# A change to a kernel

A Trainium2 kernel in Tile. Each change is traced through the code before it is run; then its result is given, and at the end why.

## The inputs

The reference program's inputs, by name, type and shape:

~~~text
x: float32 [1, 256, 64, 64]
L0_conv_Wq: float32 [256, 256]
L0_conv_Wk: float32 [256, 256]
L0_conv_Wv: float32 [256, 256]
L0_conv_Wout: float32 [256, 768]
L0_conv_bout: float32 [256]
L1_conv_w_in: float32 [256, 256]
L1_conv_b_in: float32 [256]
L1_conv_dw_w: float32 [256, 1, 3, 3]
L1_conv_dw_b: float32 [256]
L1_conv_ln_g: float32 [256]
L1_conv_ln_b: float32 [256]
L1_conv_w_off: float32 [256, 144]
L1_conv_b_off: float32 [144]
L1_conv_w_mask: float32 [256, 72]
L1_conv_b_mask: float32 [72]
L1_conv_w_out: float32 [256, 256]
L1_conv_b_out: float32 [256]
L1_conv_bn_g: float32 [256]
L1_conv_bn_b: float32 [256]
L1_conv_bn_mean: float32 [256]
L1_conv_bn_var: float32 [256]
L2_attn_wq_w: float32 [256, 256]
L2_attn_wq_b: float32 [256]
L2_attn_wk_w: float32 [256, 256]
L2_attn_wk_b: float32 [256]
L2_attn_wv_w: float32 [256, 256]
L2_attn_wv_b: float32 [256]
L2_attn_wo_w: float32 [256, 256]
L2_attn_wo_b: float32 [256]
L2_attn_wg_w: float32 [1, 1024]
L2_attn_wg_b: float32 [1]
L2_attn_kv_norm_scale: float32 [1, 8, 1, 32, 32]
L2_attn_qk_norm_scale: float32 [1, 8, 1]
L2_ffn_router_w: float32 [8, 256]
L2_ffn_w1: float32 [8, 256, 256]
L2_ffn_b1: float32 [8, 256]
L2_ffn_w2: float32 [8, 256, 256]
L2_ffn_b2: float32 [8, 256]
L3_attn_Wq: float32 [256, 256]
L3_attn_bq: float32 [256]
L3_attn_Wk: float32 [256, 256]
L3_attn_bk: float32 [256]
L3_attn_Wv: float32 [256, 256]
L3_attn_bv: float32 [256]
L3_ffn_Wg: float32 [256, 8]
L3_ffn_bg: float32 [8]
L3_ffn_W1: float32 [8, 256, 1024]
L3_ffn_b1: float32 [8, 1024]
L3_ffn_W2: float32 [8, 1024, 256]
L3_ffn_b2: float32 [8, 256]
~~~

## The kernel

This version passes the check below. Parts that the changes do not touch are left out, as marked.

~~~python
from contextlib import ExitStack
import numpy as np
import concourse.bass as bass
import concourse.tile as tile
from concourse import mybir
from concourse.masks import make_identity
F32 = mybir.dt.float32
BF16 = mybir.dt.bfloat16
I32 = mybir.dt.int32
AF = mybir.ActivationFunctionType
ALU = mybir.AluOpType
AX = mybir.AxisListType
PSUM = bass.MemoryType.PSUM
DRAM = bass.MemoryType.DRAM
P = 128
C = 256
HW = 64
N = HW * HW
NT = N // P
NB = 512
NBLK = N // NB
TPB = NB // P
NH = 8
D = C // NH
NE = 8
PT = 9
GP = NH * PT
PADW = HW + 2
HH = HW // 2
HROWS = HH + 2
VW = HW + 4
WINS = (64, 32, 16)
TR, TCOL = 8, 16
# ... lines 34 to 44 stand in the diff
NPP = _at
PR = {}
_at = 0
for _name, _n in [
    ("b_omp", 3 * GP), ("b_in", C),
    ("b_qkv2", 3 * C), ("qk_scale", NH), ("wg_b", 1), ("wo_b", C),
    ("bv3", C), ("bg3", NE),
    ("ln_g", C), ("ln_b", C), ("b_om", 3 * GP),
]:
    PR[_name] = slice(_at, _at + _n)
    _at += _n
NPR = _at
def bc(ap, axis, n):
    ap = ap.unsqueeze(axis)
    shape = list(ap.shape)
    shape[axis] = n
    return ap.to_broadcast(shape)
class Net:
    def __init__(self, tc, A):
        self.tc, self.nc, self.A = tc, tc.nc, A
        self.w = {}
        self.r = {}
    def constants(self, pool):
        nc = self.nc
        self.ident = pool.tile([P, P], F32, tag="ident", name="ident")
        make_identity(nc, self.ident)
        self.ones_row = pool.tile([1, P], F32, tag="ones_row", name="ones_row")
        nc.gpsimd.memset(self.ones_row, 1.0)
        self.one = pool.tile([P, 1], F32, tag="one", name="one")
        nc.gpsimd.memset(self.one, 1.0)
        self.ones_col = self.one
# ... lines 76 to 79 left out
        nc.gpsimd.affine_select(out=self.grp, in_=self.grp, pattern=[[-8, 16], [0, 8]], base=0,
                                channel_multiplier=1, compare_op=ALU.is_ge, fill=0.0)
        nc.gpsimd.affine_select(out=self.grp, in_=self.grp, pattern=[[8, 16], [0, 8]], base=7,
                                channel_multiplier=-1, compare_op=ALU.is_ge, fill=0.0)
        self.pp = pool.tile([P, NPP], F32, tag="pp", name="pp")
        nc.sync.dma_start(out=self.pp, in_=self.A["pp"])
    def weights(self, pool, names):
        for i, name in enumerate(names):
            src = self.A[name].rearrange("(k p) n -> p k n", p=P)
            w = pool.tile(list(src.shape), F32, tag=name, name=name)
# ... lines 90 to 92 left out
    def rows(self, pool, first, last):
        lo, hi = PR[first].start, PR[last].stop
        pr = pool.tile([P, hi - lo], F32, tag=f"pr_{first}", name="pr")
        self.nc.scalar.dma_start(out=pr, in_=self.A["pr"][lo:hi].partition_broadcast(P))
        for name, at in PR.items():
            if lo <= at.start and at.stop <= hi:
                self.r[name] = pr[:, at.start - lo : at.stop - lo]
    def par(self, name, i=0, n=1):
        at = PP[name].start + i
        return self.pp[:, at : at + n]
    def row(self, name):
        return self.r[name]
    def mm(self, out, pairs):
        for i, (lhsT, rhs) in enumerate(pairs):
            self.nc.tensor.matmul(out, lhsT, rhs, start=(i == 0), stop=(i == len(pairs) - 1))
# ... lines 108 to 116 left out
        with tc.tile_pool(name="gn", bufs=1) as pool:
# ... lines 118 to 129 left out
        with tc.tile_pool(name="gn_ps", bufs=1, space=PSUM) as ps:
# ... lines 131 to 142 left out
    def layer_norm(self, pool, x, out, eps):
        nc = self.nc
        n = x.shape[1]
        st = pool.tile([P, n, 6], F32, tag="ln_st", name="ln_st")
        mv = pool.tile([P, n, 2], F32, tag="ln_mv", name="ln_mv")
        for i in range(n):
            nc.vector.bn_stats(st[:, i, :], x[:, i, :])
            nc.vector.bn_aggr(mv[:, i, :], st[:, i, :])
        r = self.rstd(pool, mv[:, :, 1], eps, "ln_rstd")
        for i in range(n):
            nc.vector.tensor_scalar(out[:, i, :], x[:, i, :], mv[:, i, 0:1], r[:, i : i + 1], ALU.subtract, ALU.mult)
    def to_channels(self, ps_pool, tag, src, dst):
        nc = self.nc
        for k in range(2):
            ps = ps_pool.tile([P, NB], F32, tag=tag, name="tr_ps")
            for i in range(TPB):
                nc.tensor.transpose(ps[:, i * P : (i + 1) * P], src[:, i, k * P : (k + 1) * P], self.ident)
            if k == 0:
                nc.scalar.copy(dst[:, k, :], ps)
            else:
                nc.vector.tensor_copy(dst[:, k, :], ps)
    def consts0(self, pool):
# ... lines 165 to 167 left out
        for h in range(4):
            flat = self.head_at[h * D : (h + 1) * D].rearrange("p a b -> p (a b)")
# ... lines 170 to 173 left out
    def masks0(self, pool, tmp):
        nc = self.nc
        it_i = tmp.tile([P, 1], I32, tag="it_i", name="m_it")
        nc.gpsimd.iota(it_i, pattern=[[0, 1]], base=0, channel_multiplier=1)
        pos = {}
# ... lines 179 to 194 left out
        for ws in WINS:
            nr, ncol = WROWS[ws], WCOLS[ws]
            rows = tmp.tile([P, 3, TR], F32, tag="rows", name="m_rows")
            cols = tmp.tile([P, 2 * ncol + 1, TCOL], F32, tag="cols", name="m_cols")
# ... lines 199 to 207 left out
    def layer0(self, xc, x, xd, done):
        nc, tc = self.nc, self.tc
        mom = self.mom
        with tc.tile_pool(name="l0", bufs=1) as pool:
# ... lines 212 to 214 left out
            S = [pool.tile([P, NT, D], F32, tag=f"S{hf}", name=f"l0_S{hf}") for hf in range(2)]
# ... lines 216 to 220 left out
            with tc.tile_pool(name="l0m", bufs=1) as tmp:
                M = self.masks0(pool, tmp)
            self.consts0(pool)
            with tc.tile_pool(name="l0y", bufs=1) as ypool:
# ... lines 225 to 229 left out
                with (
                    tc.tile_pool(name="l0g", bufs=1) as gpool,
# ... lines 232 to 256 left out
    def project0(self, hf, y, q, k, v, S, wp, ps):
        nc, w = self.nc, self.w
        for dst, base in ((q, 0), (k, C)):
            cols = slice(base + hf * P, base + hf * P + P)
# ... lines 261 to 264 left out
        cols = slice(hf * 2 * P, (hf + 1) * 2 * P)
        for nb in range(NBLK):
            ts = slice(nb * TPB, (nb + 1) * TPB)
            kt4 = wp.tile([P, TPB, P], F32, tag="kt", name="l0_kt")
# ... lines 269 to 285 left out
            p = ps.tile([P, TPB, P], F32, tag="S", name="l0_S_ps", bufs=1)
            for i in range(TPB):
                self.mm(p[:, i, :], [(kt4[:, i, :], v[:, nb * TPB + i, :])])
            for h in range(4):
                hp = slice(h * D, (h + 1) * D)
                (nc.scalar.copy if h % 2 else nc.vector.tensor_copy)(S[hp, ts, :], p[hp, :, hp])
    def norms0(self, q, k, rec, ypool, wp, ps):
# ... lines 293 to 307 left out
        for i in range(NBLK):
            for wi, ws in enumerate(WINS):
# ... lines 310 to 320 left out
                flat = lambda a: a.rearrange("p r x -> p (r x)")
# ... lines 322 to 336 left out
    def half0(self, hf, q, k, v, S, rec, sel, M, bd, x, xd, st, wp, ps):
# ... lines 338 to 343 left out
        add = lambda o, a: nc.gpsimd.tensor_tensor(o, o, a, ALU.add)
# ... lines 345 to 354 left out
        def states(wi, fsum, i, tiles):
            b = bd[wi][i % 2]
            for h in range(4):
                hp = slice(h * D, (h + 1) * D)
# ... lines 359 to 487 left out
        xs = wp.tile([P, 2, NB], F32, tag="xs", name="l0_xs", bufs=1)
        cols = slice(I * NB, (I + 1) * NB)
# ... lines 490 to 516 left out
    def layer1(self, t, xd):
        nc, tc = self.nc, self.tc
        with tc.tile_pool(name="l1", bufs=1) as pool:
# ... lines 520 to 524 left out
            with tc.tile_pool(name="l1g", bufs=3) as gpool:
                mean, r = self.group_scale(gpool, self.mom)
                for i in range(NBLK):
                    xs = gpool.tile([P, 2, TR, HW], F32, tag="xs", name="l1_xs")
# ... lines 529 to 550 left out
        zero = pool.tile([P, 2 * C], F32, tag="zero", name="zero")
        nc.gpsimd.memset(zero, 0.0)
        for at in (0, VW - 2):
# ... lines 554 to 696 left out
                sl = wp.tile([P, 2, 2, HW], F32, tag="sl", name="sl")
# ... lines 698 to 732 left out
                        ps = ps_t.tile([P, 2, C], F32, tag="ps", name="pt_ps")
# ... lines 734 to 748 left out
        with tc.tile_pool(name="l1a_tok", bufs=4, space=PSUM) as ps:
            self.to_tokens(ps, "ps", xc, t)
    def deform(self, xc, ypad, table, pool):
# ... lines 752 to 763 left out
        base = pool.tile([P, 2, T4, GP], F32, tag="base", name="base")
        nc.vector.tensor_copy(base, base_i.rearrange("p c t g q -> p c t (g q)"))
        g_i = pool.tile([P, NH, PT], I32, tag="g_i", name="g_i")
        nc.gpsimd.iota(g_i, pattern=[[1, NH], [0, PT]], base=0, channel_multiplier=0)
# ... lines 768 to 770 left out
        with (
            tc.tile_pool(name="l1aw", bufs=1) as wp,
            tc.tile_pool(name="l1ag", bufs=2) as gpool,
# ... lines 774 to 795 left out
                pos = wp.tile([P, 2, T4, GP], F32, tag="pos", name="pos")
# ... lines 797 to 810 left out
                at = wp.tile([P, T4, GP], F32, tag="at", name="at")
# ... lines 812 to 851 left out
                    sl = wp.tile([P, NB], F32, tag="sl", name="sl", bufs=2)
# ... lines 853 to 865 left out
    def store(self, t, out):
        nc = self.nc
        with (
            self.tc.tile_pool(name="st", bufs=3) as pool,
            self.tc.tile_pool(name="st_ps", bufs=2, space=PSUM) as ps_pool,
# ... lines 871 to 877 left out
        with tc.tile_pool(name="a2", bufs=1) as pool:
# ... lines 879 to 910 left out
        nc, A = self.nc, self.A
# ... lines 912 to 926 left out
        nc.gpsimd.affine_select(out=tri, in_=tri, pattern=[[1, P]], base=0, channel_multiplier=-1,
                                compare_op=ALU.is_ge, fill=0.0)
        return tri
    def attn2_project(self, b, t, A, wg_bd, wp, ps):
        nc, w = self.nc, self.w
        tiles = slice(b * TPB, (b + 1) * TPB)
        pairs = slice(2 * b, 2 * b + 2)
        heads = lambda x: x.rearrange("p t (h d) -> p t h d", d=D)
        of = lambda nm: A[nm].rearrange("p a s h -> p s a h")[:, pairs]
# ... lines 936 to 938 left out
        nT = wp.tile([P, 2, NB], F32, tag="nT", name="a2_nT", bufs=1)
        self.to_channels(ps, "a", n, nT)
        for i in range(TPB):
            ti = b * TPB + i
# ... lines 943 to 978 left out
    def attn2_fac(self, A):
        nc, tc = self.nc, self.tc
        NS, L = NT // 2, 2 * P
# ... lines 982 to 984 left out
        ):
            seg = pool.tile([P, NS], F32, tag="seg", name="a2_seg")
            hot = pool.tile([P, NH], F32, tag="hot", name="a2_hot")
# ... lines 988 to 1017 left out
            ends = pool.tile([P, 4], F32, tag="ends", name="a2_ends")
            nc.vector.tensor_reduce(ends[:, 0:1], g, AX.X, ALU.add)
            nc.vector.tensor_reduce(ends[:, 1:2], s, AX.X, ALU.max)
            one = self.one
# ... lines 1022 to 1054 left out
    def attn2_sum(self, t, A, ked, ones_bd, wp, ps):
# ... lines 1056 to 1058 left out
        before = None
        for u in range(NT // 2):
# ... lines 1061 to 1072 left out
            for pair in range(2):
                s = ps.tile([P, 2, 2, 2, P], F32, tag="s", name="a2_s", bufs=2)
                for m in range(2):
                    for j in range(2):
                        for i in range(2):
                            hp = slice((2 * pair + i) * D, (2 * pair + i + 1) * D)
# ... lines 1079 to 1084 left out
            first = True
            for j in range(2):
                ti = 2 * u + j
                for m in range(2):
                    if before is not None:
                        nc.tensor.matmul(c[:, m, j, :], before[:, m, :], qT[:, m, j, :], start=first, stop=False)
                        first = False
# ... lines 1092 to 1099 left out
                    nxt = wp.tile([P, 2, P], F32, tag="before", name="a2_before", bufs=3)
                    nc.vector.tensor_mul(nxt, state, ones_bd)
                for m in range(2):
                    for h in range(4):
                        hp = slice(h * D, (h + 1) * D)
                        nc.tensor.matmul(c[hp, m, j, :], k[:, j, m * P + h * D : m * P + (h + 1) * D], sms[h // 2][:, h % 2, m, j, :],
                                         start=(before is None and m == 0), stop=(j == 1 and m == 1))
                if before is None:
                    first = False
                before = nxt
            cT = wp.tile([P, 2, 2, P], F32, tag="cT", name="a2_cT")
# ... lines 1111 to 1116 left out
    def attn2_any(self, t):
        nc, tc, w = self.nc, self.tc, self.w
        with tc.tile_pool(name="a2", bufs=1) as pool:
# ... lines 1120 to 1128 left out
            ):
                for b in range(NBLK):
                    tiles = slice(b * TPB, (b + 1) * TPB)
                    cv = ctxt[:, tiles, :].rearrange("p t (h e) -> p (t h) e", e=D)
                    nc.vector.tensor_mul(cv, cv, bc(fac[:, tiles, :].rearrange("p t h -> p (t h)"), 2, D))
                    cT = wp.tile([P, 2, NB], F32, tag="cT", name="cT")
                    self.to_channels(ps, "tr", ctxt[:, tiles, :], cT)
# ... lines 1136 to 1141 left out
    def attn2_chunks(self, t, ctxt, sim, gate):
        nc, tc, w, A = self.nc, self.tc, self.w, self.A
# ... lines 1144 to 1148 left out
        ):
# ... lines 1150 to 1157 left out
            for b in range(NBLK):
                tiles = slice(b * TPB, (b + 1) * TPB)
                n = wp.tile([P, TPB, C], F32, tag="n", name="a2_n", bufs=1)
                self.layer_norm(wp, t[:, tiles, :], n, 1e-5)
                nT = wp.tile([P, 2, NB], F32, tag="nT", name="a2_nT", bufs=1)
# ... lines 1163 to 1201 left out
                for i in range(TPB):
                    before = wp.tile([P, 2, P], F32, tag="before", name="a2_before")
# ... lines 1204 to 1210 left out
                    for m in range(2):
                        self.mm(p[:, m, :], [(v[:, i, m * P : (m + 1) * P], k[:, i, m * P : (m + 1) * P])])
                    nc.vector.tensor_add(state, state, p)
                    own = wp.tile([P, NH, D], F32, tag="own", name="a2_own")
                    for h in range(NH):
                        hs = slice(h * D, (h + 1) * D)
# ... lines 1217 to 1220 left out
                        for j in range(2):
                            self.mm(z_ps[:, j * NB : (j + 1) * NB], [(tri, zf[:, j * NB : (j + 1) * NB])])
# ... lines 1223 to 1225 left out
                        nc.vector.tensor_reduce(own[:, h, :], z, AX.X, ALU.add)
                    nc.vector.tensor_add(c, c, own.rearrange("p h e -> p (h e)"))
    def attn2_scans(self, sim, gate, fac):
        nc, tc = self.nc, self.tc
        with (
            tc.tile_pool(name="a2s", bufs=1) as pool,
            tc.tile_pool(name="a2s_ps", bufs=2, space=PSUM) as ps,
        ):
            rows = []
            for nm, src in (("simT", sim), ("gateT", gate)):
                dst = pool.tile([NH, N], F32, tag=nm, name=nm)
                for b in range(NBLK):
                    p = ps.tile([NH, NB], F32, tag="tr", name="a2s_tr")
                    for i in range(TPB):
                        nc.tensor.transpose(p[:, i * P : (i + 1) * P], src[:, b * TPB + i, :], self.ident)
                    nc.scalar.copy(dst[:, b * NB : (b + 1) * NB], p)
                rows.append(dst)
            s, g = rows
            one = pool.tile([NH, 1], F32, tag="one", name="a2s_one")
            nc.vector.memset(one, 1.0)
            gs = pool.tile([NH, N], F32, tag="gs", name="a2s_gs")
            nc.vector.tensor_tensor_scan(gs, one.to_broadcast([NH, N]), g, 0.0, ALU.mult, ALU.add)
            nc.vector.tensor_scalar_add(gs, gs, 1e-5)
            mx = pool.tile([NH, N], F32, tag="mx", name="a2s_mx")
            nc.vector.tensor_tensor_scan(mx, s, s, -3.4e38, ALU.max, ALU.max)
# ... lines 1251 to 1253 left out
            nc.vector.tensor_sub(decay[:, 1:], mx[:, : N - 1], mx[:, 1:])
            nc.scalar.activation(s, s, AF.Exp)
            nc.scalar.activation(decay, decay, AF.Exp)
            tot = mx
            nc.vector.tensor_tensor_scan(tot, decay, s, 0.0, ALU.mult, ALU.add)
            nc.vector.tensor_scalar_add(tot, tot, 1e-5)
            nc.vector.reciprocal(tot, tot)
            nc.vector.tensor_mul(s, s, tot)
            nc.scalar.activation(s, s, AF.Silu)
            nc.vector.reciprocal(gs, gs)
            nc.vector.scalar_tensor_tensor(s, s, 1.0, gs, ALU.add, ALU.mult)
            p = ps.tile([P, NT, NH], F32, tag="back", name="a2s_back", bufs=1)
# ... lines 1266 to 1368 stand in the diff
        with tc.tile_pool(name="a3", bufs=1) as pool:
            nT = pool.tile([P, 2, N], F32, tag="nT", name="a3_nT")
            kT = pool.tile([P, 2, N], F32, tag="kT", name="a3_kT")
            v = pool.tile([P, NT, C + 1], F32, tag="v", name="a3_v")
            nc.gpsimd.memset(v[:, :, C : C + 1], 1.0)
            big = pool.tile([P, 2, 2, NBLK], F32, tag="big", name="a3_big")
            with (
                tc.tile_pool(name="a3n", bufs=2) as wp,
                tc.tile_pool(name="a3n_ps", bufs=2, space=PSUM) as ps,
            ):
                for b in range(NBLK):
                    cols = slice(b * NB, (b + 1) * NB)
                    n = wp.tile([P, TPB, C], F32, tag="n", name="a3_n")
                    self.layer_norm(wp, t[:, b * TPB : (b + 1) * TPB, :], n, 1e-5)
                    self.to_channels(ps, "tr", n, nT[:, :, cols])
                    for m in range(2):
                        p = ps.tile([P, NB], F32, tag="k", name="a3_k_ps")
                        self.mm(p, [(wq[:, kt, C + m * P : C + (m + 1) * P], nT[:, kt, cols]) for kt in range(2)])
                        nc.scalar.activation(kT[:, m, cols], p, AF.Identity, bias=self.par("bk3", m))
                    nc.vector.tensor_reduce(big[:, 1, :, b : b + 1], kT[:, :, cols], AX.X, ALU.max, apply_absolute_value=True)
                    for i in range(TPB):
                        ti = b * TPB + i
                        p = ps.tile([P, C], F32, tag="v", name="a3_v_ps")
                        self.mm(p, [(nT[:, kt, ti * P : (ti + 1) * P], wq[:, kt, 2 * C :]) for kt in range(2)])
                        nc.vector.tensor_add(v[:, ti, :C], p, self.row("bv3"))
            with (
                tc.tile_pool(name="a3w", bufs=2) as wp,
                tc.tile_pool(name="a3_ps", bufs=1, space=PSUM) as ps,
            ):
                for b in range(NBLK):
                    qT = wp.tile([P, 2, NB], F32, tag="qT", name="a3_qT")
                    for m in range(2):
                        p = ps.tile([P, NB], F32, tag="q", name="a3_q_ps")
                        self.mm(p, [(wq[:, kt, m * P : (m + 1) * P], nT[:, kt, b * NB : (b + 1) * NB]) for kt in range(2)])
                        nc.scalar.activation(qT[:, m, :], p, AF.Identity, bias=self.par("bq3", m))
                    nc.vector.tensor_reduce(big[:, 0, :, b : b + 1], qT, AX.X, ALU.max, apply_absolute_value=True)
                    o = [ps.tile([P, C + 1], F32, tag=f"o{i}", name="a3_o_ps") for i in range(TPB)]
                    def scores(j):
                        p = ps.tile([P, NB], F32, tag="s", name="a3_s_ps", bufs=3)
                        self.mm(p, [(kT[:, m, j * P : (j + 1) * P], qT[:, m, :]) for m in range(2)])
# ... lines 1409 to 1411 left out
                    def values(j, e):
                        for i in range(TPB):
                            nc.tensor.matmul(o[i], e[:, i * P : (i + 1) * P], v[:, j, :], start=(j == 0), stop=(j == NT - 1))
                    e = scores(0)
                    for j in range(NT):
                        nxt = scores(j + 1) if j + 1 < NT else None
                        values(j, e)
                        e = nxt
                    for i in range(TPB):
                        ti = b * TPB + i
# ... lines 1422 to 1428 left out
    def attn3_any(self, t):
        nc, tc, w = self.nc, self.tc, self.w
        wq = w["w_qkv3"]
        with tc.tile_pool(name="a3", bufs=1) as pool:
            nT = pool.tile([P, 2, N], F32, tag="nT", name="a3_nT")
# ... lines 1434 to 1438 left out
            ):
                for b in range(NBLK):
                    cols = slice(b * NB, (b + 1) * NB)
# ... lines 1442 to 1444 left out
                    for m in range(2):
                        p = ps.tile([P, NB], F32, tag="k", name="a3_k_ps")
                        self.mm(p, [(wq[:, kt, C + m * P : C + (m + 1) * P], nT[:, kt, cols]) for kt in range(2)])
                        nc.scalar.activation(kT[:, m, cols], p, AF.Identity, bias=self.par("bk3", m))
                    for i in range(TPB):
                        ti = b * TPB + i
                        p = ps.tile([P, C], F32, tag="v", name="a3_v_ps")
                        self.mm(p, [(nT[:, kt, ti * P : (ti + 1) * P], wq[:, kt, 2 * C :]) for kt in range(2)])
                        nc.vector.tensor_add(v[:, ti, :], p, self.row("bv3"))
            with (
                tc.tile_pool(name="a3w", bufs=2) as wp,
                tc.tile_pool(name="a3_pss", bufs=3, space=PSUM) as ps_s,
                tc.tile_pool(name="a3_pst", bufs=2, space=PSUM) as ps_t,
                tc.tile_pool(name="a3_pso", bufs=2, space=PSUM) as ps_o,
            ):
                for b in range(NBLK):
                    qT = wp.tile([P, 2, NB], F32, tag="qT", name="a3_qT")
                    for m in range(2):
                        p = ps_s.tile([P, NB], F32, tag="s", name="a3_q_ps")
                        self.mm(p, [(wq[:, kt, m * P : (m + 1) * P], nT[:, kt, b * NB : (b + 1) * NB]) for kt in range(2)])
                        nc.scalar.activation(qT[:, m, :], p, AF.Identity, bias=self.par("bq3", m))
                    for i in range(TPB):
                        ti = b * TPB + i
                        s = wp.tile([P, N], F32, tag="s", name="a3_s")
                        mx = wp.tile([P, NBLK], F32, tag="mx", name="a3_mx")
                        for j in range(NBLK):
                            cols = slice(j * NB, (j + 1) * NB)
                            p = ps_s.tile([P, NB], F32, tag="s", name="a3_s_ps")
                            self.mm(p, [(qT[:, m, i * P : (i + 1) * P], kT[:, m, cols]) for m in range(2)])
                            nc.vector.tensor_reduce(mx[:, j : j + 1], p, AX.X, ALU.max)
                            nc.scalar.copy(s[:, cols], p)
                        top = wp.tile([P, 1], F32, tag="top", name="a3_top")
                        nc.vector.tensor_reduce(top, mx, AX.X, ALU.max)
                        nc.vector.tensor_scalar_mul(top, top, -1.0 / 16.0)
                        tot = wp.tile([P, 1], F32, tag="tot", name="a3_tot")
                        nc.scalar.activation(s, s, AF.Exp, bias=top, scale=1.0 / 16.0, accum_out=tot)
                        nc.vector.reciprocal(tot, tot)
                        o = ps_o.tile([P, C], F32, tag="o", name="a3_o_ps")
                        for j in range(NBLK):
                            p = ps_t.tile([P, NB], F32, tag="t", name="a3_t_ps")
                            for kk in range(TPB):
                                at = j * NB + kk * P
                                nc.tensor.transpose(p[:, kk * P : (kk + 1) * P], s[:, at : at + P], self.ident)
# ... lines 1488 to 1491 left out
                                                 start=(j == 0 and kk == 0), stop=(j == NBLK - 1 and kk == TPB - 1))
                        nc.vector.scalar_tensor_tensor(t[:, ti, :], o, tot, t[:, ti, :], ALU.mult, ALU.add)
    def run(self, x, out):
        tc, nc = self.tc, self.nc
        with tc.tile_pool(name="const", bufs=1) as cpool, ExitStack() as left:
            image = ExitStack()
            ipool = image.enter_context(tc.tile_pool(name="img", bufs=1, side="right"))
            xc = ipool.tile([P, 2, N], F32, tag="xc", name="xc")
            for m in range(2):
                (nc.sync, nc.scalar)[m].dma_start(out=xc[:, m, :], in_=x[m * P : (m + 1) * P, :])
# ... lines 1502 to 1507 stand in the diff
                with tc.tile_pool(name="weights1", bufs=1) as wpool:
                    self.rows(wpool, "b_omp", "b_in")
                    self.weights(wpool, ["w_in1", "w_om1p", "w_out1"])
                    self.layer1(t, xd)
                with tc.tile_pool(name="weights2", bufs=1) as wpool:
                    self.rows(wpool, "b_qkv2", "wo_b")
                    self.weights(wpool, ["w_qkv2", "w_o2"])
                    self.attn2(t)
# ... lines 1516 to 1521 stand in the diff
                self.store(t, out)
            self.general(xd, out)
    def general(self, xd, out):
        tc, nc = self.tc, self.nc
        with tc.tile_pool(name="flag", bufs=1) as pool, tc.tile_pool(name="flag_ps", bufs=1, space=PSUM) as ps:
            p = ps.tile([1, 3], F32, tag="p", name="flag_ps")
            self.mm(p, [(self.one, self.flags)])
            f3 = pool.tile([1, 3], F32, tag="f3", name="flag_f3")
            nc.vector.tensor_copy(f3, p)
            nc.vector.tensor_single_scalar(f3[:, 2:3], f3[:, 2:3], 80.0 * 16.0, ALU.is_le)
            nc.vector.tensor_scalar(f3[:, 2:3], f3[:, 2:3], -1.0, 1.0, ALU.mult, ALU.add)
            f = pool.tile([1, 1], F32, tag="f", name="flag_f")
            nc.vector.tensor_reduce(f, f3, AX.X, ALU.add)
            flag = pool.tile([1, 1], I32, tag="flag", name="flag")
            nc.vector.tensor_copy(flag, f)
            up = nc.values_load(flag[0:1, 0:1])
        with tc.If(up > 0), ExitStack() as left:
            with tc.tile_pool(name="gimg", bufs=1, side="right") as ipool:
                xc = ipool.tile([P, 2, N], F32, tag="x", name="g_x")
                nc.sync.dma_start(out=xc, in_=xd.rearrange("m p n -> p m n"))
                tpool = left.enter_context(tc.tile_pool(name="gtok", bufs=1))
                t = tpool.tile([P, NT, C], F32, tag="t", name="g_t")
                with tc.tile_pool(name="gweights1", bufs=1) as wpool:
                    self.rows(wpool, "ln_g", "b_om")
                    self.rows(wpool, "b_in", "b_in")
                    self.weights(wpool, ["w_in1", "w_out1"])
                    self.layer1_any(xc, t)
# ... lines 1549 to 1554 stand in the diff
            self.moe(t, 3, 1024, False)
            self.store(t, out)
def lay_out(i):
    i = {k: np.asarray(v) for k, v in i.items()}
    cat = np.concatenate
    cols = lambda a: a.reshape(-1, P).T
    w_om = cat([i["L1_conv_w_off"], i["L1_conv_w_mask"]], 1)
# ... lines 1562 to 1567 stand in the diff
        "w_out0": i["L0_conv_Wout"].T,
        "w_in1": i["L1_conv_w_in"],
        "w_om1": w_om,
        "w_om1p": w_om[:, by_point],
        "w_out1": i["L1_conv_w_out"],
        "w_qkv2": cat([i["L2_attn_wq_w"].T, i["L2_attn_wk_w"].T, i["L2_attn_wv_w"].T], 1),
        "w_o2": i["L2_attn_wo_w"].T,
        "w_r2": i["L2_ffn_router_w"].T,
        "w_qkv3": cat([i["L3_attn_Wq"], i["L3_attn_Wk"], i["L3_attn_Wv"]], 1),
        "w_g3": i["L3_ffn_Wg"],
# ... lines 1578 to 1589 stand in the diff
        "bout0": cols(i["L0_conv_bout"]), "dw_w": dw, "dw_b": cols(i["L1_conv_dw_b"]),
# ... lines 1591 to 1598 stand in the diff
        "ln_g": i["L1_conv_ln_g"], "ln_b": i["L1_conv_ln_b"],
        "b_om": b_om, "b_omp": b_om[by_point],
        "b_qkv2": cat([i["L2_attn_wq_b"], i["L2_attn_wk_b"], i["L2_attn_wv_b"]]),
        "qk_scale": i["L2_attn_qk_norm_scale"].reshape(-1), "wg_b": i["L2_attn_wg_b"],
        "bv3": i["L3_attn_bv"], "bg3": i["L3_ffn_bg"], "b_in": i["L1_conv_b_in"], "wo_b": i["L2_attn_wo_b"],
    }
    a["pr"] = cat([pr[k] for k in PR])
    return {k: np.ascontiguousarray(v) for k, v in a.items()}
def kernel(**inputs):
    import concourse.bacc as bacc
    from concourse.bass_utils import run_bass_kernel_spmd
    arrays = lay_out(inputs)
    arrays["x"] = np.ascontiguousarray(np.asarray(inputs["x"]).reshape(C, N))
    nc = bacc.Bacc("TRN2", target_bir_lowering=False, num_devices=1)
    A = {}
    feed = {}
    for name, a in arrays.items():
        A[name] = nc.dram_tensor(f"in_{name}", a.shape, mybir.dt.from_np(a.dtype), kind="ExternalInput").ap()
        feed[f"in_{name}"] = a
    out = nc.dram_tensor("out_0", (C, N), F32, kind="ExternalOutput").ap()
    with tile.TileContext(nc) as tc:
        Net(tc, A).run(A["x"], out)
    r = run_bass_kernel_spmd(nc, [feed], core_ids=[0])
    return r.results[0]["out_0"].reshape(1, C, HW, HW)
~~~

## The check

Each version is built for the chip and then run in the instruction-level simulator with its race detector on. The run must end, and the outputs must be finite and agree with the reference within bounds. A version can fail by a data race, a semaphore race, a deadlock, NaN or inf, wrong values, a read of memory that it has not written, or a refusal by the build. The simulator fills memory that was never written with NaN and refuses most reads of bytes that still belong to an earlier tile. Tile gives a tile its slot at its first write; tiles of one tag take their slots in the order in which the code first writes them, while other ready work may be reordered; a deadlock over slots is found when the kernel is built. The race detector takes semaphore waits and drains, with what follows from them, as order. Queue order serves between TensorE's matmuls and transposes, except in the row-tile case below; on another engine it does not order a compute instruction's write after an earlier compute instruction's read, whatever the distance. It also counts as data races, when nothing orders them, two engines on one PSUM bank and 32-partition quadrant, reads included; two matmuls from different row tiles of one tiling mode into one bank and quadrant; and two Pool instructions in which different Q7 cores both read or both write the same 16 partitions, the cores being counted from each operand's start partition. A wait on an engine's compute instruction covers its earlier compute instructions. Most reads of SBUF or PSUM bytes last written under another tensor's name are refused, padding included.

## Change 1, to the kernel above

~~~diff
--- before.py
+++ after.py
@@ -34,11 +34,13 @@
 WROWS = {64: 4, 32: 2, 16: 1}
 WCOLS = {64: 2, 32: 1, 16: 1}
 NPOS = 34 * P
+MT = 2 * P
+NTILE = 2 * N // MT + NE - 1
 PP = {}
 _at = 0
 for _name, _n in [
     ("bout0", 2), ("dw_w", 18), ("dw_b", 2), ("ln_g", 2), ("ln_b", 2), ("b_out", 2), ("bn_g", 2), ("bn_b", 2), ("bn_mean", 2),
-    ("bn_var", 2), ("f2_b1", 2 * NE), ("bq3", 2), ("bk3", 2), ("f3_b1", 8 * NE),
+    ("bn_var", 2), ("bq3", 2), ("bk3", 2),
 ]:
     PP[_name] = slice(_at, _at + _n)
     _at += _n
@@ -1266,103 +1268,208 @@
             for i in range(NT):
                 nc.tensor.transpose(p[:, i, :], s[:, i * P : (i + 1) * P], self.ident[:NH, :NH])
             nc.vector.tensor_copy(fac, p)
-    def top2(self, pool, lg):
+    def moe_consts(self, pool):
         nc = self.nc
-        S = [P, NT, NE]
-        it_i = pool.tile([P, NE], I32, tag="it_i", name="it_i")
-        nc.gpsimd.iota(it_i, pattern=[[1, NE]], base=0, channel_multiplier=0)
-        it = pool.tile([P, NE], F32, tag="it", name="it")
-        nc.vector.tensor_copy(it, it_i)
-        ms, hots = [], []
+        self.all_one = pool.tile([P, P], F32, tag="all_one", name="all_one")
+        nc.gpsimd.memset(self.all_one, 1.0)
+        self.before = pool.tile([P, P], F32, tag="before", name="before")
+        nc.gpsimd.affine_select(out=self.before, in_=self.all_one, pattern=[[1, P]], base=-1,
+                                channel_multiplier=-1, compare_op=ALU.is_ge, fill=0.0)
+        i = pool.tile([P, NTILE], I32, tag="count_i", name="count_i")
+        nc.gpsimd.iota(i, pattern=[[1, NTILE]], base=0, channel_multiplier=0)
+        self.count = pool.tile([P, NTILE], F32, tag="count", name="count")
+        nc.vector.tensor_copy(self.count, i)
+        self.base = pool.tile([P, NE], F32, tag="base", name="base")
+        nc.vector.tensor_scalar_mul(self.base, self.count[:, :NE], float(N))
+    def top2(self, pool, lg, hot, w):
+        nc = self.nc
+        it = self.count[:, :NE]
+        ms = []
         for r in range(2):
-            m = pool.tile([P, NT], F32, tag=f"m{r}", name=f"top_m{r}")
+            m = pool.tile([P, TPB], F32, tag=f"m{r}", name=f"top_m{r}")
             nc.vector.tensor_reduce(m, lg, AX.X, ALU.max)
-            key = pool.tile(S, F32, tag="key", name="top_key")
+            key = pool.tile([P, TPB, NE], F32, tag="key", name="top_key")
             nc.vector.tensor_tensor(key, lg, bc(m, 2, NE), ALU.is_equal)
-            nc.vector.scalar_tensor_tensor(key, key, -float(NE), bc(it, 1, NT), ALU.mult, ALU.add)
-            first = pool.tile([P, NT], F32, tag="first", name="top_first")
+            nc.vector.scalar_tensor_tensor(key, key, -float(NE), bc(it, 1, TPB), ALU.mult, ALU.add)
+            first = pool.tile([P, TPB], F32, tag="first", name="top_first")
             nc.vector.tensor_reduce(first, key, AX.X, ALU.min)
-            hot = pool.tile(S, F32, tag=f"hot{r}", name=f"top_hot{r}")
-            nc.vector.tensor_tensor(hot, key, bc(first, 2, NE), ALU.is_equal)
+            nc.vector.tensor_tensor(hot[:, r], key, bc(first, 2, NE), ALU.is_equal)
             if r == 0:
-                rest = pool.tile(S, F32, tag="rest", name="top_rest")
-                nc.vector.scalar_tensor_tensor(rest, hot, -3e38, lg, ALU.mult, ALU.add)
+                rest = pool.tile([P, TPB, NE], F32, tag="rest", name="top_rest")
+                nc.vector.scalar_tensor_tensor(rest, hot[:, 0], -3e38, lg, ALU.mult, ALU.add)
                 lg = rest
             ms.append(m)
-            hots.append(hot)
-        e = pool.tile([P, NT], F32, tag="e", name="top_e")
+        e = pool.tile([P, TPB], F32, tag="e", name="top_e")
         nc.vector.tensor_sub(e, ms[1], ms[0])
         nc.scalar.activation(e, e, AF.Exp)
-        w1 = pool.tile([P, NT], F32, tag="w1", name="top_w1")
-        nc.vector.tensor_scalar_add(w1, e, 1.0)
-        nc.vector.reciprocal(w1, w1)
-        nc.vector.tensor_mul(e, e, w1)
-        nc.vector.tensor_mul(hots[0], hots[0], bc(w1, 2, NE))
-        nc.vector.tensor_mul(hots[1], hots[1], bc(e, 2, NE))
-        nc.vector.tensor_add(hots[0], hots[0], hots[1])
-        return hots[0]
+        one = pool.tile([P, TPB], F32, tag="w1", name="top_w1")
+        nc.vector.tensor_scalar_add(one, e, 1.0)
+        nc.vector.reciprocal(w[:, 0], one)
+        nc.vector.tensor_mul(w[:, 1], e, w[:, 0])
+    def route(self, b, t, S, L, residual, wp, ps):
+        nc = self.nc
+        wr = self.w["w_r2" if L == 2 else "w_g3"]
+        tiles = slice(b * TPB, (b + 1) * TPB)
+        n = wp.tile([P, TPB, C], F32, tag="n", name="f_n", bufs=3)
+        self.layer_norm(wp, t[:, tiles, :], n, 1e-5)
+        if residual:
+            nc.gpsimd.tensor_tensor(t[:, tiles, :], t[:, tiles, :], n, ALU.add)
+        nT = wp.tile([P, 2, NB], F32, tag="nT", name="f_nT")
+        self.to_channels(ps, "tr", n, nT)
+        p = ps.tile([P, TPB, NE], F32, tag="lg", name="f_lg_ps")
+        for i in range(TPB):
+            self.mm(p[:, i, :], [(nT[:, kt, i * P : (i + 1) * P], wr[:, kt, :]) for kt in range(2)])
+        lg = wp.tile([P, TPB, NE], F32, tag="lg", name="f_lg")
+        if L == 2:
+            nc.vector.tensor_copy(lg, p)
+        else:
+            nc.vector.tensor_add(lg, p, bc(self.row("bg3"), 1, TPB))
+        hot = wp.tile([P, 2, TPB, NE], F32, tag="hot", name="f_hot")
+        self.top2(wp, lg, hot, S["w"][:, :, tiles])
+        both = wp.tile([P, TPB, NE], F32, tag="both", name="f_both")
+        nc.vector.tensor_add(both, hot[:, 0], hot[:, 1])
+        cum = wp.tile([P, TPB + 1, NE], F32, tag="cum", name="f_cum")
+        if b == 0:
+            nc.vector.memset(cum[:, 0, :], 0.0)
+        else:
+            nc.vector.tensor_copy(cum[:, 0, :], S["cum"][:, TPB, :])
+        for i in range(TPB):
+            nc.vector.tensor_add(cum[:, i + 1, :], cum[:, i, :], both[:, i, :])
+        S["cum"] = cum
+        pos = ps.tile([P, TPB, NE], F32, tag="pos", name="f_pos_ps")
+        flat = lambda a: a.rearrange("p i e -> p (i e)")
+        self.mm(flat(pos), [(self.before, flat(both)), (self.all_one, flat(cum[:, :TPB, :]))])
+        at = wp.tile([P, TPB, NE], F32, tag="at", name="f_at")
+        nc.vector.tensor_add(at, pos, bc(self.base, 1, TPB))
+        nc.vector.tensor_tensor(hot, hot, bc(at, 1, 2), ALU.mult)
+        slot = wp.tile([P, 2, TPB], F32, tag="slot", name="f_slot")
+        nc.vector.tensor_reduce(slot, hot, AX.X, ALU.add)
+        nc.vector.tensor_copy(S["slot"][:, :, tiles], slot)
+        for i in range(TPB):
+            for r in range(2):
+                nc.gpsimd.indirect_dma_start(
+                    out=self.xs[:, :], in_=n[:, i, :], in_offset=None,
+                    out_offset=bass.IndirectOffsetOnAxis(ap=S["slot"][:, r, b * TPB + i : b * TPB + i + 1], axis=0),
+                )
+    def tile_table(self, pool, S, ps):
+        nc = self.nc
+        tl = lambda shape, tag, dt=F32: pool.tile(shape, dt, tag=tag, name="f_" + tag)
+        c_ps = ps.tile([1, NE], F32, tag="lg", name="f_cnt_ps")
+        self.mm(c_ps, [(self.one, S["cum"][:, TPB, :])])
+        ci = tl([1, NE], "ci", I32)
+        nc.vector.tensor_copy(ci, c_ps)
+        nc.vector.tensor_single_scalar(ci, ci, MT - 1, ALU.add)
+        nc.vector.tensor_single_scalar(ci, ci, MT.bit_length() - 1, ALU.arith_shift_right)
+        cnt = tl([1, NE], "cnt")
+        nc.vector.tensor_copy(cnt, ci)
+        ends = tl([1, NE], "ends")
+        nc.vector.tensor_copy(ends[:, 0:1], cnt[:, 0:1])
+        for e in range(1, NE):
+            nc.vector.tensor_add(ends[:, e : e + 1], ends[:, e - 1 : e], cnt[:, e : e + 1])
+        last = tl([1, 1], "last")
+        nc.vector.tensor_scalar_add(last, ends[:, NE - 1 : NE], -1.0)
+        tau = tl([1, NTILE], "tau")
+        nc.vector.tensor_scalar(tau, self.count[0:1, :], last, None, ALU.min)
+        past = tl([1, NTILE, NE], "past")
+        nc.vector.tensor_tensor(past, bc(ends, 1, NTILE), bc(tau, 2, NE), ALU.is_le)
+        ex = tl([1, NTILE], "ex")
+        nc.vector.tensor_reduce(ex, past, AX.X, ALU.add)
+        nc.vector.tensor_tensor(past, past, bc(cnt, 1, NTILE), ALU.mult)
+        skip = tl([1, NTILE], "skip")
+        nc.vector.tensor_reduce(skip, past, AX.X, ALU.add)
+        nc.vector.tensor_sub(tau, tau, skip)
+        nc.vector.tensor_scalar_mul(tau, tau, float(MT))
+        nc.vector.scalar_tensor_tensor(tau, ex, float(N), tau, ALU.mult, ALU.add)
+        nc.vector.tensor_scalar_mul(ex, ex, float(P))
+        tab = tl([1, 2, NTILE], "tab", I32)
+        nc.vector.tensor_copy(tab[:, 0, :], ex)
+        nc.vector.tensor_copy(tab[:, 1, :], tau)
+        return tab
+    def experts(self, L, hidden, tab, wp, ps):
+        nc, A = self.nc, self.A
+        KH = hidden // P
+        NI = MT // P
+        why = "worked out from counts of tokens"
+        def load(i):
+            e = nc.values_load(tab[0:1, 0, i : i + 1], engines=[mybir.EngineType.SP], min_val=0, max_val=(NE - 1) * P,
+                               skip_runtime_bounds_check_because=why)
+            row = nc.values_load(tab[0:1, 1, i : i + 1], engines=[mybir.EngineType.SP], min_val=0, max_val=NE * N - MT,
+                                 skip_runtime_bounds_check_because=why)
+            x = wp.tile([P, NI, C], F32, tag="x", name="f_x")
+            nc.sync.dma_start(out=x, in_=self.xs[bass.ds(row, MT), :].rearrange("(i p) c -> p i c", p=P))
+            w1 = wp.tile([P, 2 * hidden + KH], F32, tag="w1", name="f_w1")
+            nc.sync.dma_start(out=w1, in_=A[f"f{L}_w1"][bass.ds(e, P), :])
+            w2 = wp.tile([P, KH * C + C], F32, tag="w2", name="f_w2")
+            nc.sync.dma_start(out=w2, in_=A[f"f{L}_w2"][bass.ds(e, P), :])
+            return row, x, w1, w2
+        def turn(x):
+            p = ps.tile([P, 2, MT], F32, tag="x", name="f_x_ps", bufs=2)
+            for k in range(2):
+                for i in range(NI):
+                    nc.tensor.transpose(p[:, k, i * P : (i + 1) * P], x[:, i, k * P : (k + 1) * P], self.ident)
+            xT = wp.tile([P, 2, MT], F32, tag="xT", name="f_xT")
+            nc.vector.tensor_copy(xT, p)
+            return xT
+        def first(xT, w1):
+            h = wp.tile([P, KH, MT], F32, tag="h", name="f_h")
+            for m in range(KH):
+                if m % 2 == 0:
+                    p = ps.tile([P, 2, MT], F32, tag="h", name="f_h_ps", bufs=3)
+                q = p[:, m % 2, :]
+                self.mm(q, [(w1[:, kt * hidden + m * P : kt * hidden + (m + 1) * P], xT[:, kt, :]) for kt in range(2)])
+                nc.scalar.activation(h[:, m, :], q, AF.Gelu, bias=w1[:, 2 * hidden + m : 2 * hidden + m + 1])
+            return h
+        def second(h, w2, row):
+            p = ps.tile([P, NI, C], F32, tag="y", name="f_y_ps", bufs=2)
+            y = wp.tile([P, NI, C], F32, tag="y", name="f_y")
+            for i in range(NI):
+                self.mm(p[:, i, :], [(h[:, m, i * P : (i + 1) * P], w2[:, m * C : (m + 1) * C]) for m in range(KH)])
+            nc.vector.tensor_tensor(y, p, bc(w2[:, KH * C :], 1, NI), ALU.add)
+            nc.sync.dma_start(out=self.ys[bass.ds(row, MT), :].rearrange("(i p) c -> p i c", p=P), in_=y)
+        ld = {i: load(i) for i in range(2)}
+        xT = turn(ld[0][1])
+        done = None
+        for i in range(NTILE):
+            if i + 2 < NTILE:
+                ld[i + 2] = load(i + 2)
+            row, _, w1, w2 = ld.pop(i)
+            h = first(xT, w1)
+            if i + 1 < NTILE:
+                xT = turn(ld[i + 1][1])
+            if done is not None:
+                second(*done)
+            done = (h, w2, row)
+        second(*done)
+    def combine(self, ti, t, S, wp):
+        nc = self.nc
+        for r in range(2):
+            y = wp.tile([P, C], F32, tag=f"g{r}", name="f_g", bufs=3)
+            nc.gpsimd.indirect_dma_start(
+                out=y[:, :], out_offset=None, in_=self.ys[:, :],
+                in_offset=bass.IndirectOffsetOnAxis(ap=S["slot"][:, r, ti : ti + 1], axis=0),
+            )
+            nc.vector.scalar_tensor_tensor(t[:, ti, :], y, S["w"][:, r, ti : ti + 1], t[:, ti, :], ALU.mult, ALU.add)
     def moe(self, t, L, hidden, residual):
-        nc, tc, A = self.nc, self.tc, self.A
-        KH = hidden // P
-        wr = self.w["w_r2" if L == 2 else "w_g3"]
-        b1 = "f2_b1" if L == 2 else "f3_b1"
-        with (
-            tc.tile_pool(name=f"f{L}", bufs=1) as pool,
-            tc.tile_pool(name=f"f{L}e", bufs=2) as ep,
-        ):
-            nT = pool.tile([P, 2, N], F32, tag="nT", name="f_nT")
-            lg = pool.tile([P, NT, NE], F32, tag="lg", name="f_lg")
-            b2 = pool.tile([NE, C], F32, tag="b2", name="f_b2")
-            nc.sync.dma_start(out=b2, in_=A[f"f{L}_b2"])
+        tc = self.tc
+        with tc.tile_pool(name=f"f{L}", bufs=1) as pool:
+            S = {
+                "w": pool.tile([P, 2, NT], F32, tag="w", name="f_w"),
+                "slot": pool.tile([P, 2, NT], I32, tag="slot", name="f_slot"),
+            }
             with (
                 tc.tile_pool(name=f"f{L}n", bufs=2) as wp,
                 tc.tile_pool(name=f"f{L}n_ps", bufs=2, space=PSUM) as ps,
             ):
                 for b in range(NBLK):
-                    tiles = slice(b * TPB, (b + 1) * TPB)
-                    n = wp.tile([P, TPB, C], F32, tag="n", name="f_n")
-                    self.layer_norm(wp, t[:, tiles, :], n, 1e-5)
-                    if residual:
-                        nc.gpsimd.tensor_tensor(t[:, tiles, :], t[:, tiles, :], n, ALU.add)
-                    self.to_channels(ps, "tr", n, nT[:, :, b * NB : (b + 1) * NB])
-                    p = ps.tile([P, TPB, NE], F32, tag="lg", name="f_lg_ps")
-                    for i in range(TPB):
-                        at = slice((b * TPB + i) * P, (b * TPB + i + 1) * P)
-                        self.mm(p[:, i, :], [(nT[:, kt, at], wr[:, kt, :]) for kt in range(2)])
-                    if L == 2:
-                        nc.vector.tensor_copy(lg[:, tiles, :], p)
-                    else:
-                        nc.vector.tensor_add(lg[:, tiles, :], p, bc(self.row("bg3"), 1, TPB))
-            comb = self.top2(pool, lg)
+                    self.route(b, t, S, L, residual, wp, ps)
+                tab = self.tile_table(pool, S, ps)
             with (
-                tc.tile_pool(name=f"f{L}h", bufs=2) as hp,
-                tc.tile_pool(name=f"f{L}_ps1", bufs=3, space=PSUM) as ps1,
-                tc.tile_pool(name=f"f{L}_ps2", bufs=3, space=PSUM) as ps2,
+                tc.tile_pool(name=f"f{L}e", bufs=3) as wp,
+                tc.tile_pool(name=f"f{L}e_ps", bufs=1, space=PSUM) as ps,
             ):
-                for i in range(NT):
-                    p = ps1.tile([NE, P], F32, tag="h", name="f_cT_ps")
-                    nc.tensor.transpose(p, comb[:, i, :], self.ident)
-                    cT = hp.tile([NE, P], F32, tag="cT", name="f_cT")
-                    nc.scalar.copy(cT, p)
-                    o = ps2.tile([P, C], F32, tag="o", name="f_b_ps")
-                    self.mm(o, [(cT, b2)])
-                    nc.vector.tensor_add(t[:, i, :], t[:, i, :], o)
-                for e in range(NE):
-                    w1 = ep.tile([P, 2, hidden], F32, tag="w1", name="f_w1")
-                    nc.sync.dma_start(out=w1, in_=A[f"f{L}_w1"][e].rearrange("(k p) h -> p k h", p=P))
-                    w2 = ep.tile([P, KH, C], F32, tag="w2", name="f_w2")
-                    nc.scalar.dma_start(out=w2, in_=A[f"f{L}_w2"][e].rearrange("(k p) d -> p k d", p=P))
-                    for b in range(NBLK):
-                        h = hp.tile([P, KH, NB], F32, tag="h", name="f_h")
-                        for m in range(KH):
-                            p = ps1.tile([P, NB], F32, tag="h", name="f_h_ps")
-                            self.mm(p, [(w1[:, kt, m * P : (m + 1) * P], nT[:, kt, b * NB : (b + 1) * NB]) for kt in range(2)])
-                            nc.scalar.activation(h[:, m, :], p, AF.Gelu, bias=self.par(b1, e * KH + m))
-                        for i in range(TPB):
-                            o = ps2.tile([P, C], F32, tag="o", name="f_o_ps")
-                            self.mm(o, [(h[:, m, i * P : (i + 1) * P], w2[:, m, :]) for m in range(KH)])
-                            ti = b * TPB + i
-                            nc.vector.scalar_tensor_tensor(t[:, ti, :], o, comb[:, ti, e : e + 1], t[:, ti, :], ALU.mult, ALU.add)
+                self.experts(L, hidden, tab, wp, ps)
+                for ti in range(NT):
+                    self.combine(ti, t, S, wp)
     def attn3(self, t):
         nc, tc, w = self.nc, self.tc, self.w
         wq = w["w_qkv3"]
@@ -1502,6 +1609,8 @@
             self.constants(cpool)
             dpool = left.enter_context(tc.tile_pool(name="imgd", bufs=1, space=DRAM))
             xd = dpool.tile([2, P, N], F32, tag="xd", name="xd")
+            self.xs = dpool.tile([NE * N, C], F32, tag="xs", name="xs")
+            self.ys = dpool.tile([NE * N, C], F32, tag="ys", name="ys")
             self.layer0(xc, x, xd, image.close)
             with tc.tile_pool(name="tok", bufs=1) as tpool:
                 t = tpool.tile([P, NT, C], F32, tag="t", name="t")
@@ -1516,6 +1625,7 @@
                 with tc.tile_pool(name="weights3", bufs=1) as wpool:
                     self.rows(wpool, "bv3", "bg3")
                     self.weights(wpool, ["w_r2", "w_qkv3", "w_g3"])
+                    self.moe_consts(wpool)
                     self.moe(t, 2, 256, True)
                     self.attn3(t)
                     self.moe(t, 3, 1024, False)
@@ -1549,6 +1659,7 @@
             wpool = left.enter_context(tc.tile_pool(name="gweights2", bufs=1))
             self.rows(wpool, "b_qkv2", "bg3")
             self.weights(wpool, ["w_qkv2", "w_o2", "w_r2", "w_qkv3", "w_g3"])
+            self.moe_consts(wpool)
             self.attn2_any(t)
             self.moe(t, 2, 256, True)
             self.attn3_any(t)
@@ -1562,6 +1673,9 @@
     b_om = cat([i["L1_conv_b_off"], i["L1_conv_b_mask"]])
     at = np.arange(2 * GP).reshape(NH, PT, 2).transpose(2, 1, 0).reshape(-1)
     by_point = cat([at, 2 * GP + np.arange(GP).reshape(NH, PT).T.reshape(-1)])
+    split = lambda w: w.reshape(NE, -1, P, w.shape[-1]).transpose(0, 2, 1, 3).reshape(NE * P, -1)
+    first = lambda w, b: cat([split(w), b.reshape(NE, -1, P).transpose(0, 2, 1).reshape(NE * P, -1)], 1)
+    second = lambda w, b: cat([split(w), np.repeat(b, P, 0)], 1)
     a = {
         "w_qk0": cat([i["L0_conv_Wq"].T, i["L0_conv_Wk"].T], 1),
         "w_kv0": cat([i["L0_conv_W" + a][h * P : (h + 1) * P].T for h in range(2) for a in "kv"], 1),
@@ -1578,12 +1692,10 @@
         "kvn_ed": i["L2_attn_kv_norm_scale"].reshape(NH, D, D).transpose(0, 2, 1).reshape(-1),
         "kvn_de": i["L2_attn_kv_norm_scale"].reshape(NH * D, D),
         "wg": i["L2_attn_wg_w"].reshape(D, D),
-        "f2_w1": i["L2_ffn_w1"],
-        "f2_w2": i["L2_ffn_w2"],
-        "f2_b2": i["L2_ffn_b2"],
-        "f3_w1": i["L3_ffn_W1"],
-        "f3_w2": i["L3_ffn_W2"],
-        "f3_b2": i["L3_ffn_b2"],
+        "f2_w1": first(i["L2_ffn_w1"], i["L2_ffn_b1"]),
+        "f2_w2": second(i["L2_ffn_w2"], i["L2_ffn_b2"]),
+        "f3_w1": first(i["L3_ffn_W1"], i["L3_ffn_b1"]),
+        "f3_w2": second(i["L3_ffn_W2"], i["L3_ffn_b2"]),
     }
     dw = i["L1_conv_dw_w"].reshape(2, P, PT).transpose(1, 0, 2).reshape(P, 2 * PT)
     pp = {
@@ -1591,8 +1703,7 @@
         "ln_g": cols(i["L1_conv_ln_g"]), "ln_b": cols(i["L1_conv_ln_b"]), "b_out": cols(i["L1_conv_b_out"]),
         "bn_g": cols(i["L1_conv_bn_g"]), "bn_b": cols(i["L1_conv_bn_b"]),
         "bn_mean": cols(i["L1_conv_bn_mean"]), "bn_var": cols(i["L1_conv_bn_var"]),
-        "f2_b1": cols(i["L2_ffn_b1"]), "bq3": cols(i["L3_attn_bq"]), "bk3": cols(i["L3_attn_bk"]),
-        "f3_b1": cols(i["L3_ffn_b1"]),
+        "bq3": cols(i["L3_attn_bq"]), "bk3": cols(i["L3_attn_bk"]),
     }
     a["pp"] = cat([pp[k] for k in PP], 1)
     pr = {
~~~

### Trace

1. The diff in order.
 - Constants: adds MT = 256 and NTILE = 2·4096/256 + 7 = 39. `f2_b1` and `f3_b1` leave PP.
 - `moe_consts`: `all_one`, `before`, `count`, `base`.
 - `top2`: works on one block and writes `hot[:, r]` and `w`.
 - `route`: PSUM tags `tr`, `lg`, `pos`, tiles `hot`, `both`, `cum`, `at`, `slot`, and indirect scatters into DRAM `xs`.
 - `tile_table`: one-partition arithmetic giving `tab`.
 - `experts`: register loads, DRAM reads at a dynamic row, PSUM tags `x`, `h`, `y`, stores to `ys`.
 - `combine`: indirect gathers from `ys`.
 - `moe`: calls these in turn.
 - `run`: allocates `xs` and `ys`, [32768, 256] each, and both paths call `moe_consts`.
 - `lay_out`: packs weights and biases by expert.

2. Constants. `before` keeps i − 1 − p >= 0, so as lhsT it sums partitions p < m, an exclusive prefix. `all_one` times `cum[:, :TPB]` adds all tokens of earlier tiles. `base` is e·4096. All are written in `moe_consts`, before either `moe`, under the names read later.

3. Does `top2` still mark one expert per rank? `key` is it − 8 for the maxima and its minimum picks the first; `hot` has exactly one 1. For r = 1 the chosen logit has −3e38 added. The weights are w0 = 1/(1+e) and w1 = e·w0. These match the old formulas.

4. Does `cum` survive its two slots? Block 0 writes slot 0 with a memset. Block 1 takes slot 1 and copies `S["cum"][:, TPB, :]` from slot 0. Block 2 takes slot 0 after block 1's reads. The last, block 7, is read by `tile_table` inside the same pool. It holds. The six PSUM banks of `tr`, `lg`, `pos` at bufs=2 fit in eight.

5. Slots. `hot` times `at`, reduced over experts, gives e·4096 + rank. The largest is 32767, exact in fp32 and inside `xs`. Tokens of the same expert get different ranks, so no index repeats within one scatter of 128 rows. Each expert has at most 4096 entries, so its region never overflows.

6. `tile_table`. `ci` becomes (count + 255) >> 8, `ends` the running sum, `tau` = min(i, ends[7] − 1). With `last` as the ceiling, `ex` counts the ended experts and is at most 7. The row is ex·4096 + (tau − skip)·256. At i = 0 it is the first nonempty expert's base. At i = 38 it usually repeats the last tile. The sum of ceilings is at most 32 + 7 = 39, so every tile is covered. The row is at most 32768 − 256, within the declared maximum.

7. Weight layout. `split` gives [NE·P, k·hidden], so `w1[:, kt * hidden + m * P ...]` is row kt·128+p. The bias column 2·hidden + m is b[m·128+p]. `w2` ends with the bias repeated on all partitions. Widths for 1024 are 2056 and 2304, as the tiles declare.

8. Space in `experts`, L = 3: x 2048, w1 8224, w2 9216, xT 2048, h 8192, y 2048, g0 and g1 1024 each: 33824 B, times three 101472 B. `t` is 32768 B. This is far from the roughly 208 KiB limit. PSUM: x 2, h 3, y 2, seven banks.

9. Bank use in `first`. For m even a new `p` is taken and its first half is read by ScalarE, while m odd writes the other half of the same bank. The two touch one tensor, and bank-level tracking orders them. The second group's start clears bits only after the first group has ended, so no sum is lost. The same holds for `p[:, i, :]` in `second`.

10. Do the repeated tail tiles race on `ys`? Their rows are register values of one DRAM tile, all issued from SP. The completion order of two DMAs on one queue is not given by the queue, but the framework tracks WAW on the tile and emits the waits. The repeats also write equal values.

11. Who writes the rows of `xs` that `load` reads? The only writer is the scatter in `route`: 32 tiles × 2 ranks × 128 rows = 8192 of 32768 rows. Expert e has rows e·4096 to e·4096 + count − 1. `load` reads `self.xs[bass.ds(row, MT), :]`, always 256 full rows. With a count of 1000, for example, the fourth tile spans ranks 768 to 1023, and ranks 1000 to 1023 have no writer. No memset or fill of `xs` stands in `run`, `moe_consts` or `moe`. Only if all eight counts were multiples of 256 would the gap vanish, which routing by real logits does not give.

12. Does anything mask those rows? `load` copies all of them into `x`, and `turn` transposes all 128 partitions of each half. If the DMA lets them through, NaN rows enter TensorE. Were the transpose pure movement, the NaN would stay in its token's column through `first` and `second` and land in `ys` rows that `combine` never gathers. The output could then be finite; the Trainium skill does not say that a transpose isolates NaN. Even so, the never-written bytes are read by DMA, and the check counts that read itself.

13. `combine` gathers only slots that were routed, each covered by a tile from step 6. The same slots serve as scatter and gather indices. In the second `moe`, leftovers of the first fill some padding with finite rows, but the first call comes earlier with nothing there.

14. Weighing: routing, table, layout, banks and space hold. The one fault is the partly filled last tile of an expert, read from `xs` in the first `moe` call. It is met on every schedule with ordinary counts. The forecast is a refusal for reading never-written DRAM rows, which could be reported as NaN on the way; a pass remains possible if the isolated padding is tolerated.

Verdict before the run: it reads memory that it has not written, or goes out of bounds (chance of passing: 23 in 100).

### Result

The version produced NaN or inf.

~~~text
NonfiniteError: xs_84 has 3840 nan elements, 5.859375%
~~~

## Trying a fix

Step 11 found it. 3840 NaNs at 5.859375% mean a read of 65536 elements, one 256-row `xs` tile, with 15 unwritten rows of 256. The rows need finite values before routing. `ys` has unwritten rows too, inside the source that `combine` names whole, so both are filled.

~~~diff
--- before.py
+++ after.py
@@ -1612,4 +1612,10 @@
             self.xs = dpool.tile([NE * N, C], F32, tag="xs", name="xs")
             self.ys = dpool.tile([NE * N, C], F32, tag="ys", name="ys")
+            with tc.tile_pool(name="fill", bufs=1) as fpool:
+                blank = fpool.tile([P, 16, C], F32, tag="blank", name="blank")
+                nc.gpsimd.memset(blank, 0.0)
+                for dst in (self.xs, self.ys):
+                    for i in range(NE * N // (16 * P)):
+                        nc.sync.dma_start(out=dst[i * 16 * P : (i + 1) * 16 * P, :].rearrange("(p a) c -> p a c", p=P), in_=blank)
             self.layer0(xc, x, xd, image.close)
             with tc.tile_pool(name="tok", bufs=1) as tpool:
~~~

Sixteen DMAs of 2048 rows cover all 32768 rows of each buffer, and the tracked writes order them before scatters and expert stores. Padding is then zero in the first `moe` and finite afterwards. The source takes 16 KiB per partition only until its pool closes, beside 32 KiB for `xc`, so space should hold. The main risk is a second fault in the dynamic rows, register loads or integer shift that the NaN read had hidden. Chance of passing: 80 in 100.

The patched version passed the check.

The pass confirms that defined contents in the padding cure the fault; the patched version was not run on a chip. The `xs` fill supplies the missing writes. No run tested the `ys` fill alone, so its need is not proven: `combine` gathers only stored rows. The patch adds 32 DMAs over both buffers, and whatever reuses the space of `blank` must wait for them. By the code, filling only the padding rows of `xs` should also do, but no run tested it.

## Why change 1 failed

Memory that a DMA copies must have been written, whether or not its values reach the output; the rule comes from the check's description of NaN in unwritten memory. Before the change, `moe` read `nT`, which its own loop over `NBLK` had filled completely.

On a chip the result is unclear. Finite leftovers stay in their own token rows, which `combine` never gathers. Leftover NaN bits would enter `nc.tensor.transpose`, and nothing run here shows whether they stay in their own token's column.

The trace in hindsight. The forecast found the right cause, and step 11 decided it.

Step 12's "the check counts that read itself" held, in the form of a `NonfiniteError` over the contents, with no refusal of unwritten bytes named. Step 14 put that refusal first and kept NaN as the alternative, which is what came.

The result settles that the padding is not tolerated. Step 12's question of whether a transpose isolates NaN stays open. Step 10 held: the patched version keeps `self.ys` at `NE * N` rows and the stores at register rows, and it passed with the race detector on. The risks that the try named in the dynamic rows, the register loads and the integer shift did not show.

To carry over. When rows are scattered into a DRAM buffer by count and read back in fixed-size tiles, compare the rows written with the rows read for the last partly filled tile of each group, and look for a fill of the padding before the first read.
